# A change to a kernel

A Trainium2 kernel in raw Bass. Each change is traced through the code before it is run; then its result is given, and at the end why.

## The inputs

From the reference program:

~~~python
kernel_name = 'mk_audio_tower_d1_tok_aud1d768_r4_e335ca'
~~~

The reference program's inputs, by name, type and shape:

~~~text
x: float32 [64, 20000]
L0_tok_conv_w0: float32 [128, 1, 10]
L0_tok_ln_g0: float32 [128]
L0_tok_ln_b0: float32 [128]
L0_tok_conv_w1: float32 [128, 128, 3]
L0_tok_ln_g1: float32 [128]
L0_tok_ln_b1: float32 [128]
L0_tok_conv_w2: float32 [128, 128, 3]
L0_tok_ln_g2: float32 [128]
L0_tok_ln_b2: float32 [128]
L0_tok_conv_w3: float32 [128, 128, 3]
L0_tok_ln_g3: float32 [128]
L0_tok_ln_b3: float32 [128]
L0_tok_conv_w4: float32 [128, 128, 3]
L0_tok_ln_g4: float32 [128]
L0_tok_ln_b4: float32 [128]
L0_tok_conv_w5: float32 [128, 128, 2]
L0_tok_ln_g5: float32 [128]
L0_tok_ln_b5: float32 [128]
L0_tok_conv_w6: float32 [128, 128, 2]
L0_tok_ln_g6: float32 [128]
L0_tok_ln_b6: float32 [128]
L0_tok_fln_g: float32 [128]
L0_tok_fln_b: float32 [128]
L0_tok_proj_w: float32 [128, 192]
L0_tok_proj_b: float32 [192]
L0_attn_w_qkv: float32 [192, 576]
L0_attn_b_qkv: float32 [576]
L0_attn_w_proj: float32 [192, 192]
L0_attn_b_proj: float32 [192]
L0_ffn_Wsc: float32 [192, 4]
L0_ffn_bsc: float32 [4]
L0_ffn_W1c: float32 [4, 192, 768]
L0_ffn_b1c: float32 [4, 768]
L0_ffn_W2c: float32 [4, 768, 192]
L0_ffn_b2c: float32 [4, 192]
L0_ffn_Wsu: float32 [192, 4]
L0_ffn_bsu: float32 [4]
L0_ffn_W1u: float32 [4, 192, 768]
L0_ffn_b1u: float32 [4, 768]
L0_ffn_W2u: float32 [4, 768, 192]
L0_ffn_b2u: float32 [4, 192]
~~~

## The kernel

This version passes the check below. Parts that the changes do not touch are left out, as marked.

~~~python
from contextlib import ExitStack
import numpy as np
import concourse.bass as bass
from concourse import mybir
ALU = mybir.AluOpType
ACT = mybir.ActivationFunctionType
F32 = mybir.dt.float32
I32 = mybir.dt.int32
U32 = mybir.dt.uint32
BF16 = mybir.dt.bfloat16
AX_X = mybir.AxisListType.X
P = 128
B, SAMPLES = 64, 20000
STRIDE0, TAPS0 = 5, 10
RES0 = 16
Q = SAMPLES // (STRIDE0 * RES0)
SPAN = STRIDE0 * RES0
HALF = RES0 // 2
PITCH = 16
XR = HALF * PITCH
PAIRS = B // 2
# ... lines 22 to 24 left out
QUAD = 32
T5, T6 = 124, 62
PAD6 = 64
C, C2 = 128, 192
# ... lines 29 to 31 left out
NE, FF = 4, 768
FC = FF // P
CAP = B * T6 // NE
TAP0 = {1: 0, 2: 3, 3: 6, 4: 9, 5: 12, 6: 14, 7: 16}
NTAP = 17
TOKENS = B * T6
COMMON = (TOKENS + NE * (P - 1)) // P
UNIQUE = (TOKENS - CAP + NE * (P - 1)) // P
UNIQUE += (COMMON + UNIQUE) % 2
# ... lines 41 to 46 stand in the diff
        [(6, 0)], [(7, 0)]]
PAIRED = 3
def slots_of(unit):
# ... lines 50 to 57 left out
UNIT_AT = [u for u, unit in enumerate(UNITS + [unit for step in LAST for unit in step]) for _ in slots_of(unit)]
PAIR_TILES = np.cumsum([0] + [int(x[0] <= PAIRED) for x in SLOTS + ENDING]).tolist()
NP = PAIR_TILES[NS]
SPREAD = {4: N, 5: 2 * T5, 6: 2 * T6, 7: 2 * T6}
LAG = 8
BATCH = 6
FIRST = 2
PARTS = 3
# ... lines 66 to 70 left out
DEPTH = 4
# ... lines 72 to 79 left out
EXTRA = {0: {"early": "a4", "late": "c-2 c-1"},
         1: {"even": "c0 c1", "mid": "n-0"},
         2: {"first": "z n-1 a5", "early": "n-2", "half": "c2 y", "last": "c3 s c4 a6"},
         3: {"late": "x6", "last": "a7"},
         4: {"last": "c5"},
         5: {"first": "c6", "early": "c7 n00 n01", "late": "a8"},
         6: {"half": "c8 c9 n02", "even": "a0 b w"},
# ... lines 87 to 147 left out
def finish_order():
# ... lines 149 to 167 left out
    for step, units in enumerate(LAST):
# ... lines 169 to 178 left out
        for _ in range(min(len(todo), 2)):
# ... lines 180 to 200 left out
def columns_of(k):
    _, row, _ = batch_of(k)
    n = SPREAD.get(slot_of(k)[0], N) // 4
    if k < NS and k % NS == BESIDE:
        return row - 1, slice(BLK, BLK + n)
    return row, slice(0, n)
# ... lines 207 to 216 left out
def added_before(k):
    return PAIR_TILES[k] if k >= 0 else PAIR_TILES[k + NS] - NP
# ... lines 219 to 226 stand in the diff
        def psum(name, shape):
            return ctx.enter_context(nc.psum_tensor(name, shape, F32))
        def sem(name):
            return ctx.enter_context(nc.semaphore(name))
# ... lines 231 to 235 left out
        ps_a = psum("ps_a", [P, 512])
        l0_banks = [ps_c, ps_a, ps_w[:, 0, :], ps_w[:, 1, :]]
        up_banks = [ps_w, ps_y]
        out_banks = [ps_r, ps_c]
# ... lines 240 to 251 left out
        tri_sb = sb("tri_sb", [P, P])
# ... lines 253 to 261 left out
        sizes = [RES0 * 2 * QP, 8 * 2 * QP, 4 * 2 * QP, 2 * 2 * QP, 2 * Q, 2 * T5, 2 * T6]
# ... lines 263 to 280 left out
        starts = dict(zip(size_of, np.cumsum([at[7] + n_work] + list(size_of.values()))))
        def view(name):
            a = pool[0:views[name][0], starts[name]:starts[name] + size_of[name]]
            if len(views[name]) == 3:
                a = a.rearrange("p (a n) -> p a n", a=views[name][1])
            return a
        wcv, w0r, spread = view("wcv"), view("w0r"), view("spread")
        projw_sb, projb_sb, wqkv_sb, bkv_sb = view("projw_sb"), view("projb_sb"), view("wqkv_sb"), view("bkv_sb")
        wproj_sb, bproj_sb = view("wproj_sb"), view("bproj_sb")
        wmid = view("wmid")
        vv, y0, na, nb, c2, d2 = view("vv"), view("y0"), view("na"), view("nb"), view("c2"), view("d2")
        rstd, rest = view("rstd"), view("rest")
        hb, hp, xn, xnT, qT, kv = view("hb"), view("hp"), view("xn"), view("xnT"), view("qT"), view("kv")
        km_flat, ms_flat, oT, x2T = view("km"), view("ms"), view("oT"), view("x2T")
# ... lines 295 to 310 left out
        nout = sb("nout", [P, 2, PAD6])
# ... lines 312 to 316 left out
        def spare():
            c = next(credits)
            return credit[:, c:c + 1]
# ... lines 320 to 330 stand in the diff
        load_w = sem("load_w")
        load_x = sem("load_x")
        inited = sem("inited")
# ... lines 334 to 354 left out
        xn_ready = sem("xn_ready")
        l0_ready = sem("l0_ready")
        l0_gelu = sem("l0_gelu")
        att_ps = sem("att_ps")
        att_sb = sem("att_sb")
# ... lines 360 to 365 stand in the diff
        exp_done = sem("exp_done")
        count_ready = sem("count_ready")
        count_sum = sem("count_sum")
        placed = sem("placed")
# ... lines 370 to 377 stand in the diff
        w1_ready = sem("w1_ready")
        hid_ps = sem("hid_ps")
# ... lines 380 to 390 stand in the diff
            nonlocal o
            o += n
            return pool[:, o - n:o]
        w1_all = take(2 * NE * 2 * FF)
# ... lines 395 to 401 stand in the diff
        ntile = take(NE * PAIRS).rearrange("p (e j) -> p e j", e=NE)
        later = take(NE * TILES).rearrange("p (e j) -> p e j", e=NE)
        b2_sb = take(2 * NE * C2).rearrange("p (e n) -> p e n", e=2 * NE)
        assert o <= pool.shape[1], (o, pool.shape)
        wm = sb("wm", [P, 2, PAIRS])
        cnt = sb("cnt", [P, 8, NE])
# ... lines 408 to 417 stand in the diff
        ATT_LINKS = 7
# ... lines 419 to 426 stand in the diff
            return src[:, r % R, :, r // R:r // R + Q]
        def wide(a):
# ... lines 429 to 435 left out
        @block.sync
        def _(sp):
# ... lines 438 to 444 stand in the diff
                             (wqkv_sb[:, 0, :], wqkv[0:P, :]), (wqkv_sb[0:CB, 1, :], wqkv[P:C2, :]),
                             (bq_sb[:, 0:1], bq[0:P, :]), (bq_sb[0:CB, 1:2], bq[P:C2, :]),
# ... lines 447 to 450 left out
                sp.dma_start(dst, src).then_inc(load_w, 16)
            def load_pair(i):
                cols = xt[:, bass.ds(i * N, N)]
                for n in range(RES0):
                    r, h, j, _ = tile_of(n)
                    lo = STRIDE0 * r
                    k = min(TAPS0, SPAN - lo)
                    p0 = PITCH * j
                    sp.dma_start(xin[p0:p0 + k, h, :], cols[lo:lo + k, :]).then_inc(load_x, 16)
                    if k < TAPS0:
                        over = xt[0:TAPS0 - k, bass.ds(i * N, N)].rearrange("p (b q) -> p b q", b=2)
                        sp.dma_start(xin[p0 + k:p0 + TAPS0, h, :].rearrange("p (b q) -> p b q", b=2)[:, :, 0:Q - 1],
                                     over[:, :, 1:Q]).then_inc(load_x, 16)
            sp.wait_ge(xin_inited, 1)
            load_pair(0)
# ... lines 466 to 475 stand in the diff
                at_e = w1_all[:, e * 2 * FF:(e + 1) * 2 * FF]
                sp.dma_start(at_e[:, 0:FF], w1[e * C2:e * C2 + P, :]).then_inc(w_load, 16)
                sp.dma_start(at_e[0:CB, FF:2 * FF], w1[e * C2 + P:(e + 1) * C2, :]).then_inc(w_load, 16)
                sp.dma_start(at_e[CB:CB + 1, FF:2 * FF], b1[e:e + 1, :]).then_inc(w_load, 16)
                sp.dma_start(w2_all[:, e * FC * C2:(e + 1) * FC * C2].rearrange("p (c n) -> p c n", c=FC),
# ... lines 481 to 516 stand in the diff
            nc.gpsimd.memset(xin, 0.0).then_inc(xin_inited, 1)
            nc.gpsimd.memset(mhalf[:], -0.5)
            nc.gpsimd.memset(act0, 0.0)
            nc.gpsimd.memset(act1, 0.0)
            nc.gpsimd.memset(act2, 0.0)
            nc.gpsimd.memset(act3, 0.0)
            nc.gpsimd.memset(pool[:, at[4]:at[7]], 0.0)
# ... lines 524 to 530 stand in the diff
            def body(i, first=False):
                if not first:
                    token_rstd(i - 1, 6)
                token_rstd(i, 0)
            body(0, first=True)
            with pool_e.Fori(0, PAIRS - 1) as j:
                body(j + 1)
# ... lines 538 to 561 stand in the diff
            def attention(i, k):
                if k not in ON_SCALAR + (7,):
                    return
# ... lines 565 to 577 left out
            def l0_tile(i, n):
                r, _, _, q = tile_of(n)
# ... lines 580 to 583 left out
            def share(i, k):
                act.wait_ge(shared_ready, i * (NP // 2) + added_before(k) // 2 + 1)
                if not (isinstance(i, int) and i * NP + added_before(k) == 0):
                    act.wait_ge(added, i * NP + added_before(k))
                nc.scalar.activation(shared, ps_c[:, 0:N], ACT.Identity).then_inc(c_done, 1)
            def squares(i, k):
                T = i * NS + k
                layer, _ = slot_of(k)
# ... lines 592 to 599 left out
                if not (isinstance(T, int) and T < 2):
                    act.wait_ge(summed, T - 1)
                nc.scalar.activation(sq[:, k % 2, 0:n], ycp[:, k % YCOPIES, 0:n], ACT.Square).then_inc(sq_done, 1)
            def finish(i, k):
# ... lines 604 to 606 left out
                src = nrm[:, k % 2, 0:n].rearrange("p (b q) -> p b q", b=2)
# ... lines 608 to 624 left out
            act.wait_ge(load_w, 16 * N_WLOADS)
            for _ in range(2):
                nc.scalar.activation(spare(), mean_sb[:, 0:1], ACT.Gelu).then_inc(gelu_done, 1)
            for n in range(RES0):
                l0_tile(0, n)
            body(0, first=True)
            with act.Fori(0, PAIRS - 2) as j:
# ... lines 632 to 650 left out
            with act.Fori(0, TILES // 2) as g:
# ... lines 652 to 654 left out
        def _(dve):
            links = [0]
            def link(ins, base=0):
                links[0] += 1
                ins.then_inc(dve_seq, 1)
                dve.wait_ge(dve_seq, base + links[0])
# ... lines 661 to 665 left out
            nc.vector.memset(oT[CB:P, 1, :], 0.0)
            dve.wait_ge(inited, 1)
            dve.wait_ge(load_w, 16 * N_WLOADS)
# ... lines 669 to 674 stand in the diff
            link(nc.vector.tensor_scalar(wmean[:], wmean[:], 1.0 / C, None, ALU.mult))
            link(nc.vector.tensor_tensor(wcv[:], wcv[:], wmean[:].unsqueeze(2).to_broadcast([P, NTAP, C]), ALU.subtract))
# ... lines 677 to 679 left out
            link(nc.vector.tensor_copy(w0c[:, :, 0:TAPS0], ps_a[:, 0:TAPS0].unsqueeze(1).to_broadcast([P, HALF, TAPS0])))
            nc.vector.memset(spare(), 0.0).then_inc(w0_done, 1)
            dve.wait_ge(w0_ps, 2)
            link(nc.vector.tensor_tensor(gram[:], ps_a[0:XR, 0:XR], gmask_sb[:], ALU.mult))
            link(nc.vector.tensor_copy(w0t[:], ps_a[0:XR, P:2 * P]))
            for m in range(2):
                last = nc.vector.tensor_scalar(w0r[:, m, :], w0t[:], mmask_sb[:, m:m + 1], None, ALU.mult)
            last.then_inc(w0_done, 1)
            assert links[0] == LINK0, links
            def products(i):
                dve.wait_ge(z_ready, i + 1)
                nc.vector.tensor_tensor(prod, ps_w[0:XR, 0:2, 0:N], xin, ALU.mult).then_inc(prod_done, 1)
            def samples(i):
# ... lines 693 to 695 left out
                nc.vector.tensor_tensor(normal_of, rstd_of, samples_of, ALU.mult).then_inc(xn_ready, 1)
            def moments(src, base):
                link(nc.vector.bn_stats(st[:], src), base)
# ... lines 699 to 701 left out
            def layernorm(i, k):
                dve.wait_ge(trstd_ready, i * 2 + k // 6 + 1)
                last = nc.vector.tensor_scalar(xn[:, 0:C2], hb[:], mv[:, 0:1], trs[:], ALU.subtract, ALU.mult)
                if k == 0:
                    last = nc.vector.tensor_tensor(hp[:], hb[:], bproj_sb[:], ALU.add)
                last.then_inc(att_sb, 1)
            def attention(i, k):
                if k in ON_SCALAR:
                    return
                links[0] = LINK0 + {0: 0, 3: 3, 6: 4}.get(k, 0)
# ... lines 712 to 717 stand in the diff
                if k == 3:
                    link(nc.vector.tensor_tensor(kv[:], ps_a[:, 0:2 * C2], bkv_sb[:], ALU.add), base)
                    for b in range(2):
                        last = nc.vector.tensor_scalar(km[:, b, :], kv[:, 0:C2], bmask_sb[:, b:b + 1], None, ALU.mult)
                elif k == 4:
                    m = ps_a[:, 0:2 * C2].rearrange("p (b n) -> p b n", b=2)
                    nc.vector.tensor_tensor(ms[:, :, 0:P], m[:, :, 0:P],
                                            amask_sb[:, 0:P].unsqueeze(1).to_broadcast([P, 2, P]), ALU.mult)
# ... lines 726 to 738 stand in the diff
                    last = nc.vector.tensor_tensor(lg_flat[:, bass.ds(i * 2 * NE, 2 * NE)],
                                                   ps_a[:, 0:2 * NE], br_sb[:], ALU.add)
                last.then_inc(att_sb, 1)
            stt, ts, tt = nc.vector.scalar_tensor_tensor, nc.vector.tensor_scalar, nc.vector.tensor_tensor
            def statistics(i, batch, piece):
                Bn = i * NB + batch + 1
                n = [4 * piece]
                alone = isinstance(i, int) and i == -1
                prepared = PAIRS if isinstance(i, int) and i == PAIRS - 1 else i + 2
                count, base = (newton, 0) if alone else (stat_seq, Bn * STEPS)
                w = WIDE if batch == SAMPLES_IN and not alone else BLK
                def then(ins):
                    n[0] += 1
                    ins.then_inc(count, 1)
                    dve.wait_ge(count, base + n[0])
# ... lines 754 to 756 left out
                if piece == 0:
# ... lines 758 to 762 left out
                    then(ts(at(y0).bitcast(I32), at(vv).bitcast(I32), -0.5, float(0x5F3759DF), ALU.mult, ALU.add))
                    then(tt(at(na), at(y0), at(y0), ALU.mult))
                    then(tt(at(nb), at(na), at(vv), ALU.mult))
                elif piece == 1:
                    then(stt(at(na), at(nb), -10.0 / 3.0, at(nb), ALU.add, ALU.mult))
                    then(stt(at(d2), at(na), 5.0, at(y0), ALU.add, ALU.mult))
                    then(stt(at(na), at(d2), -0.5 * 0.375 ** 3, at(d2), ALU.mult, ALU.mult))
                    then(tt(at(c2), at(na), at(vv), ALU.mult))
                else:
                    if batch == SAMPLES_IN + 1:
                        dve.wait_ge(pbc_ready, prepared)
                    stt(at(high), at(c2), 1.5 * 0.375, at(d2), ALU.add, ALU.mult)
                    then(stt(at(rstd), at(c2), 1.5 * 0.375, at(d2), ALU.add, ALU.mult))
# ... lines 776 to 798 left out
            def add_shared(i, k, first):
# ... lines 800 to 802 left out
                nc.vector.tensor_tensor(ycp[:, k % YCOPIES, :], ps_y[:, 0 if first else 1, 0:N], shared,
                                        ALU.add).then_inc(added, 1)
            def normalise(i, k):
                T = i * NS + k
                layer, _ = slot_of(k)
# ... lines 808 to 814 left out
                nc.vector.tensor_tensor(nrm[:, k % 2, 0:n], ycp[:, k % YCOPIES, 0:n], ps_r[:, 0:n],
                                        ALU.mult).then_inc(norm_done, 1)
            def body(i, first=False, with_next=True):
                for what, k in order(first, with_next):
# ... lines 819 to 836 left out
            for piece in range(3):
                statistics(-1, SAMPLES_IN, piece)
# ... lines 839 to 844 stand in the diff
            for what, k in finish_order():
                if what == "newton":
# ... lines 847 to 857 left out
            dve.wait_ge(att_sb, ATT * (PAIRS + DEPTH) + 1)
            nc.vector.memset(spare(), 0.0).then_inc(logits_done, 1)
            steps = [0]
            def then(ins):
                steps[0] += 1
                ins.then_inc(route_seq, 1)
                dve.wait_ge(route_seq, steps[0])
            def row(r, n=1):
                return rt[:, r, 0:n * PAIRS]
            def mat(r):
                return rt[:, r, :].rearrange("p (e j) -> p e j", e=NE)
            def rep(a):
                return a.unsqueeze(1).to_broadcast([P, NE, PAIRS])
            logit = [lg[:, DEPTH:DEPTH + PAIRS, NE * u:NE * (u + 1)] for u in range(2)]
            for u in range(2):
                then(nc.vector.tensor_reduce(row(3 + u), logit[u], AX_X, ALU.max))
                then(nc.vector.tensor_tensor(mat(1 + u), logit[u].rearrange("p j e -> p e j"), rep(row(3 + u)), ALU.subtract))
                then(nc.vector.tensor_scalar(rt[:, 5 + u, :], rt[:, 1 + u, :], 0.0, None, ALU.is_equal))
            nc.vector.memset(spare(), 0.0).then_inc(shifted, 1)
            dve.wait_ge(exp_done, 1)
            for u in range(2):
                then(nc.vector.tensor_reduce(row(3 + u), mat(1 + u).rearrange("p e j -> p j e"), AX_X, ALU.add))
                then(nc.vector.reciprocal(row(7 + u), row(3 + u)))
                then(nc.vector.reciprocal(row(9 + u), row(7 + u)))
                then(nc.vector.tensor_tensor(row(9 + u), row(9 + u), row(7 + u), ALU.mult))
                then(nc.vector.tensor_copy(row(11), mat(5 + u)[:, 0, :]))
# ... lines 884 to 888 left out
            for u in range(2):
                then(nc.vector.tensor_scalar(rt[:, 5 + u, :], rt[:, 5 + u, :], valid_sb[:], None, ALU.mult))
# ... lines 891 to 904 left out
            def expert_tiles(counted):
# ... lines 906 to 908 left out
                then(nc.vector.tensor_scalar(cnt[:, 6, :], cnt[:, 6, :], 1.0 / P, None, ALU.mult))
                then(nc.vector.tensor_tensor(ntile, cnt[:, 6, :].unsqueeze(2).to_broadcast([P, NE, PAIRS]),
                                             rep(iota_sb[:, 0:PAIRS]), ALU.is_gt))
# ... lines 912 to 915 left out
            def tile_experts(u):
                base, tiles = (0, COMMON) if u == 0 else (COMMON, UNIQUE)
                for e in range(1, NE):
                    nc.vector.tensor_scalar(later[:, e, 0:tiles], iota_sb[:, 0:tiles], begin[:, e:e + 1], None, ALU.is_ge)
# ... lines 920 to 923 left out
            def token_rows(u):
                base = 0 if u == 0 else COMMON
                then(nc.vector.tensor_tensor(rt[:, a, :], rt[:, a, :], ps_a[:, 256:384], ALU.add))
                then(nc.vector.tensor_scalar(begin[:], begin[:], float(P), None, ALU.mult))
                then(nc.vector.tensor_tensor(mat(a), mat(a), begin[:].unsqueeze(2).to_broadcast([P, NE, PAIRS]), ALU.add))
# ... lines 929 to 940 stand in the diff
            tile_experts(0)
            token_rows(0)
            then(nc.vector.tensor_tensor(mat(13), mat(5), rep(row(7)), ALU.mult))
# ... lines 944 to 947 left out
            seq0 = steps[0]
            def count_above(b):
                nc.vector.tensor_tensor(cand, thr, step, ALU.add).then_inc(route_seq, 1)
                dve.wait_ge(route_seq, b * PER + (seq0 + 1))
                nc.vector.tensor_tensor(mat(14), mat(13), cand.unsqueeze(2).to_broadcast([P, NE, PAIRS]),
# ... lines 953 to 955 left out
            def next_bit(b):
                dve.wait_ge(count_sum, b + 2)
                nc.vector.scalar_tensor_tensor(ge, ps_a[:, 0:NE], float(CAP), step, ALU.is_ge, ALU.mult).then_inc(route_seq, 1)
# ... lines 959 to 961 left out
                nc.vector.tensor_scalar(step, step, 0.5, None, ALU.mult).then_inc(route_seq, 1)
                dve.wait_ge(route_seq, b * PER + (seq0 + 5))
                count_above(b + 1)
            def ties():
                tb = thr.unsqueeze(2).to_broadcast([P, NE, PAIRS])
                then(nc.vector.tensor_tensor(mat(15), mat(13), tb, ALU.is_gt))
                then(nc.vector.tensor_tensor(mat(16), mat(13), tb, ALU.is_equal))
                then(nc.vector.tensor_tensor(mat(16), mat(16), mat(5), ALU.mult))
                nc.vector.tensor_reduce(cnt[:, 4, :], mat(15), AX_X, ALU.add).then_inc(count_ready, 1)
            def tie_ranks():
                dve.wait_ge(count_sum, BITS + 2)
                then(nc.vector.tensor_scalar(cnt[:, 5, :], ps_a[:, 0:NE], -1.0, float(CAP), ALU.mult, ALU.add))
                before()
            def dropped():
                then(nc.vector.tensor_tensor(rt[:, a, :], rt[:, a, :], ps_a[:, 256:384], ALU.add))
                then(nc.vector.tensor_tensor(mat(20), mat(a), cnt[:, 5, :].unsqueeze(2).to_broadcast([P, NE, PAIRS]), ALU.is_lt))
                then(nc.vector.tensor_tensor(rt[:, 20, :], rt[:, 20, :], rt[:, 16, :], ALU.mult))
                then(nc.vector.tensor_tensor(rt[:, 15, :], rt[:, 15, :], rt[:, 20, :], ALU.add))
                then(nc.vector.tensor_reduce(row(21), mat(15).rearrange("p e j -> p j e"), AX_X, ALU.add))
                then(nc.vector.tensor_scalar(row(21), row(21), -1.0, 1.0, ALU.mult, ALU.add))
                then(nc.vector.tensor_tensor(wm[:, 1, :], wm[:, 1, :], row(21), ALU.mult))
                then(nc.vector.tensor_tensor(mat(16), mat(6), rep(row(21)), ALU.mult))
                nc.vector.memset(spare(), 0.0).then_inc(count_ready, 1)
            dve.wait_ge(small_load, 16)
            dve.wait_ge(w_load, 16 * 4 * 2 * NE)
# ... lines 987 to 993 stand in the diff
                e = dve.value_load(expert[0:1, bass.ds(t, 1)], min_val=0, max_val=2 * NE - 1)
                if free:
                    dve.wait_ge(hid_ps, 2 * t - 2)
                nc.vector.tensor_copy(w1_cur[k][:, 0, :], w1_all[:, bass.ds(e * (2 * FF), FF)])
                nc.vector.tensor_copy(w1_cur[k][0:CB + 1, 1, :],
# ... lines 999 to 1012 stand in the diff
            first_weights(0, 0, False)
            channel_major(0, 0)
# ... lines 1015 to 1019 left out
            def two_tiles(g, k1=None, k2=None, k3=None):
# ... lines 1021 to 1027 left out
                first_weights(2 * g + 4, 0)
                if k3:
                    k3()
                channel_major(2 * g + 4, 0)
                expert_rows(2 * g + 2, 0, g + 1)
            done = (BITS - EARLY) // 3
            with dve.Fori(0, done) as g:
                two_tiles(g, lambda: next_bit(3 * g + EARLY), lambda: next_bit(3 * g + (EARLY + 1)),
                          lambda: next_bit(3 * g + (EARLY + 2)))
            steps[0] += BITS * PER + 2
            two_tiles(done, None, ties, None)
            two_tiles(done + 1, tie_ranks, dropped, None)
            two_tiles(done + 2, lambda: expert_tiles(BITS + 3), lambda: tile_experts(1), lambda: token_rows(1))
            with dve.Fori(0, TILES // 2 - 2 - done - 3) as g:
                two_tiles(g + (done + 3))
            first_weights(TILES - 1, 1)
            channel_major(TILES - 1, 1)
# ... lines 1045 to 1067 stand in the diff
            pe.wait_ge(load_w, 16 * N_WLOADS)
            last = mm(ps_a[:, 0:TAPS0], center_sb[:], w0_sb[:], start=True, stop=True)
# ... lines 1070 to 1076 left out
            pe.wait_ge(inited, 1)
            def prep(i, what):
# ... lines 1079 to 1084 left out
                elif what == "psum":
                    first = isinstance(i, int) and i == 0
                    pe.wait_ge(prod_done, i + 1)
                    for h in range(2):
                        for j in range(4):
                            last = mm(ps_v[QUAD * j:QUAD * (j + 1), 0:BLK], rmask_sb[:, HALF * (1 - h):HALF * (1 - h) + QUAD],
                                      prod[:, h, j * BLK:(j + 1) * BLK], start=(first and h == 0), stop=(first and h == 1))
                    last.then_inc(psum_ready, 1)
                elif what == "pbc":
                    if isinstance(i, int) and i == 0:
# ... lines 1095 to 1104 left out
            def l0_group(i, g, u, att_read):
                if g == 0:
                    pe.wait_ge(xn_ready, i + 1)
# ... lines 1108 to 1113 left out
                for n in range(GROUPS * g, GROUPS * (g + 1)):
                    _, h, j, q = tile_of(n)
                    rows = slice(QUAD * q, QUAD * (q + 1))
                    last = mm(l0_banks[q][:, 0:N], w0r[rows, j % 2, :], xnorm[rows, h, :], start=True, stop=True)
                last.then_inc(l0_ready, 1)
            def need(i, layer, r, k):
                count = source(layer, r, k)
                if layer == 1:
                    pe.wait_ge(l0_gelu, i * RES0 + count)
                elif not isinstance(i, int) or i * NS + count > 2:
                    pe.wait_ge(gelu_done, i * NS + count)
# ... lines 1125 to 1155 left out
            def single(i, k, evicted):
                layer, _ = slot_of(k)
                n = SPREAD[layer]
                if layer == 4:
                    rows = [(t, act3[:, t % 2, :, t // 2:t // 2 + Q]) for t in (0, 2, 1)]
                elif layer == 5:
                    rows = [(t, act4[:, :, t:t + 2 * T5 - 1:2]) for t in range(2)]
                elif layer == 6:
                    rows = [(t, act5[:, :, t:t + 2 * T6 - 1:2]) for t in range(2)]
                else:
                    rows = [(0, act6.rearrange("p (b q) -> p b q", b=2))]
# ... lines 1167 to 1173 left out
            def colsum(i, k):
                batch, place_in, slots = batch_of(k)
                row, cols = columns_of(k)
# ... lines 1177 to 1187 left out
            def bcast(i, k):
                batch, _, _ = batch_of(k)
                row, cols = columns_of(k)
# ... lines 1191 to 1293 left out
            def count_masks(n):
                pe.wait_ge(count_ready, n)
                mm(ps_a[:, 128:256], ones_pp[:], rt[:, 16, :], start=True, stop=True)
                mm(ps_a[:, 256:384], tri_sb[:], rt[:, 16, :], start=True, stop=True).then_inc(count_sum, 1)
# ... lines 1298 to 1307 left out
            pe.wait_ge(placed, 1)
            def transpose(t, k, turn):
                pe.wait_ge(x_load[k], 16 * turn + 16)
                pe.wait_ge(xt_sb, t + 1)
                nc.tensor.transpose(ps_v[:, 0:P], xt_tok[k][:, 0:P], id_sb[:])
                nc.tensor.transpose(ps_v[0:CB, P:2 * P], xt_tok[k][:, P:C2], id_sb[:]).then_inc(xt_ps, 1)
            def up(t, k):
                pe.wait_ge(xt_sb, t + 2)
# ... lines 1316 to 1323 left out
            def down(t, k):
                e = pe.value_load(expert[0:1, bass.ds(t, 1)], min_val=0, max_val=2 * NE - 1)
                pe.wait_ge(hid_sb, 2 * t + 2)
                pe.wait_ge(y_sb, t + 1)
# ... lines 1328 to 1350 left out
            done = (BITS - EARLY) // 3
# ... lines 1352 to 1354 left out
            two_tiles(done)
            two_tiles(done + 1, count_ties, None, None)
            two_tiles(done + 2, lambda: count_masks(BITS + 4), None, None)
            with pe.Fori(0, half - 4 - done) as g:
                two_tiles(g + (done + 3))
            pe.wait_ge(placed, 2)
            with pe.Fori(0, TILES // 2 - 1 - half) as g:
                two_tiles(g + (half - 1))
            up(TILES - 2, 0)
            transpose(TILES - 1, 1, TILES // 2 - 1)
            down(TILES - 3, 1)
            up(TILES - 1, 1)
            down(TILES - 2, 0)
            down(TILES - 1, 1)
_OUT = (B, T6, C2)
def _constants():
    f = np.float32
    p = np.arange(P)
    ident = np.eye(P, dtype=f)
    rows, taps = np.arange(XR) // PITCH, np.arange(XR) % PITCH
    amask = np.zeros((P, C2), f)
    amask[:, 0:P] = (p[:, None] // HEAD == p[None, :] // HEAD) * HEAD ** -0.5
    amask[0:CB, P:] = amask[0:CB, 0:CB]
    quad, row = np.divmod(np.arange(4 * BATCH), BATCH)
    select = ((p[:, None] // QUAD == quad[None, :]) & (p[:, None] % QUAD // PARTS == row[None, :])).astype(f)
    return {
        "ident": ident,
        "center": (ident - f(1.0 / P)).astype(f),
        "ones": np.ones((P, P), f),
        "onesc": np.tile(((np.arange(64) >= 27) & (np.arange(64) < 27 + PARTS)).astype(f) / f(P), (P, 1)),
        "gmask": ((rows[:, None] == rows[None, :]) / P).astype(f),
        "rmask": (rows[:, None] + SAMPLE_ROW + HALF == np.arange(5 * HALF)[None, :]).astype(f),
        "mmask": ((rows[:, None] % 2 == np.arange(2)[None, :]) & (taps[:, None] < TAPS0)).astype(f),
        "amask": amask,
        "valid": (p % PAD6 < T6).astype(f)[:, None].copy(),
        "bmask": ((p[:, None] // PAD6 == np.arange(2)[None, :]) & (p[:, None] % PAD6 < T6)).astype(f),
        "tri": (p[:, None] < p[None, :]).astype(f),
        "iota": np.tile(np.arange(PAIRS + 2, dtype=f), (P, 1)),
        "ids": (np.arange(PAIRS)[None, :] * P + p[:, None]).astype(f),
# ... lines 1394 to 1399 stand in the diff
    import concourse.bacc as bacc
    from concourse.bass_utils import run_bass_kernel_spmd
    a = {k: np.asarray(v) for k, v in inputs.items()}
    tok, att, ffn = "L0_tok_", "L0_attn_", "L0_ffn_"
    arrays = {
        "xt": a["x"].reshape(B, Q, SPAN).transpose(2, 0, 1).reshape(SPAN, B * Q),
        "w0": a[tok + "conv_w0"][:, 0, :],
        "wc": np.concatenate([a[f"{tok}conv_w{i}"].transpose(1, 2, 0) for i in range(1, 7)], axis=1),
        "aff": np.stack([np.stack([a[f"{tok}ln_{c}{i}"] for i in range(7)] + [a[f"{tok}fln_{c}"]], axis=1)
                         for c in "gb"], axis=1),
# ... lines 1410 to 1412 left out
        "wr": np.concatenate([a[ffn + "Wsc"], a[ffn + "Wsu"]], axis=1),
        "br": np.concatenate([a[ffn + "bsc"], a[ffn + "bsu"]]),
        "w1": np.concatenate([a[ffn + "W1c"], a[ffn + "W1u"]]).reshape(2 * NE * C2, FF),
        "b1": np.concatenate([a[ffn + "b1c"], a[ffn + "b1u"]]).reshape(2 * NE, FF),
        "w2": np.concatenate([a[ffn + "W2c"], a[ffn + "W2u"]]).reshape(2 * NE * FF, C2),
        "b2": np.concatenate([a[ffn + "b2c"], a[ffn + "b2u"]]).reshape(-1),
        **_constants(),
    }
    arrays = {f"in_{k}": np.ascontiguousarray(v) for k, v in arrays.items()}
# ... lines 1422 to 1430 stand in the diff
~~~

## The check

Each version is built for the chip and then run in the instruction-level simulator with its race detector on. The run must end, and the outputs must be finite and agree with the reference within bounds. A version can fail by a data race, a semaphore race, a deadlock, NaN or inf, wrong values, a read of memory that it has not written, or a refusal by the build. The simulator fills memory that was never written with NaN and refuses most reads of bytes that still belong to an earlier tile.

## Change 1, to the kernel above

~~~diff
--- before.py
+++ after.py
@@ -41,6 +41,8 @@
 TILES = COMMON + UNIQUE
 ROWS = TILES * P
 TRASH = [ROWS, ROWS + PAIRS * P]
+ROW = C2 + 2
+SKIPPED = 1 << 20
 UNITS = [(1, 0), (2, 0), (2, 2), (4, 0), (6, 0), (1, 2), (1, 4), (1, 6), (3, 0), (5, 0), (7, 0)]
 TURN = {1: 0, 2: 1, 3: 1, 4: 2, 5: 2, 6: 3, 7: 3}
 LAST = [[(2, 0), (2, 2), (4, 0), (6, 0)], [(3, 0), (5, 0), (7, 0)], [(4, 0), (6, 0)], [(5, 0), (7, 0)],
@@ -219,8 +221,8 @@
 def unit_at(k):
     return UNIT_AT[k] if k >= 0 else UNIT_AT[k + NS] - NU
 def audio_tower(nc, xt, w0, wc, aff, projw, projb, wqkv, bq, bkv, wproj, bproj, wr, br, w1, b1, w2, b2,
-                ident, center, ones, onesc, gmask, rmask, mmask, amask, valid, bmask, tri, iota, ids, select, spread_rows, partm,
-                xs_dram, yc_dram, yu_dram, out):
+                ident, center, ones, onesc, gmask, rmask, mmask, amask, valid, bmask, tri, iota, ids, select, spread_rows, out_ids, partm,
+                xs_dram, out):
     with ExitStack() as ctx:
         def sb(name, shape, dt=F32):
             return ctx.enter_context(nc.sbuf_tensor(name, shape, dt))
@@ -320,11 +322,9 @@
         tv = sb("tv", [P, 1])
         trs = sb("trs", [P, 1])
         NT = PAIRS + DEPTH
-        h2 = sb("h2", [P, PAIRS, C2])
-        x2 = sb("x2", [P, PAIRS, C2])
+        x2 = sb("x2", [P, PAIRS, ROW])
         lg = sb("lg", [P, NT, 2 * NE])
         x2_flat = x2[:].rearrange("p j n -> p (j n)")
-        h2_flat = h2[:].rearrange("p j n -> p (j n)")
         def place(j):
             return (j + DEPTH) % PAIRS
         lg_flat = lg[:].rearrange("p j n -> p (j n)")
@@ -360,6 +360,7 @@
         tvar_ready = sem("tvar_ready")
         trstd_ready = sem("trstd_ready")
         dve_seq = sem("dve_seq")
+        h2_stored = sem("h2_stored")
         logits_done = sem("logits_done")
         route_seq = sem("route_seq")
         shifted = sem("shifted")
@@ -370,8 +371,7 @@
         cleared = sem("cleared")
         w_load = sem("w_load")
         scattered = [sem("scattered_c"), sem("scattered_u")]
-        gathered_c = sem("gathered_c")
-        gathered_u = [sem(f"gathered_u{q}") for q in range(4)]
+        row_read = [sem("row_read0"), sem("row_read1")]
         x_load = [sem("x_load0"), sem("x_load1")]
         xt_ps = sem("xt_ps")
         xt_sb = sem("xt_sb")
@@ -380,11 +380,9 @@
         hid_sb = sem("hid_sb")
         down_ps = sem("down_ps")
         y_sb = sem("y_sb")
-        y_store = [sem("y_store0"), sem("y_store1")]
-        mixed_c = sem("mixed_c")
-        mixed_u = sem("mixed_u")
+        row_sum = sem("row_sum")
+        row_stored = [sem("row_stored0"), sem("row_stored1")]
         small_load = sem("small_load")
-        stored = sem("stored")
         block = ctx.enter_context(nc.Block())
         o = 0
         def take(n):
@@ -395,7 +393,9 @@
         w2_all = take(2 * NE * FC * C2)
         w1_cur = [take(2 * FF).rearrange("p (c f) -> p c f", c=2) for _ in range(2)]
         hid = [take(FF).rearrange("p (f n) -> p f n", f=FC) for _ in range(2)]
-        xt_tok = [take(C2) for _ in range(2)]
+        xt_tok = [take(ROW) for _ in range(2)]
+        h_tok = [take(C2) for _ in range(2)]
+        meta = take(2 * TILES)
         xt_ch = [take(2 * P).rearrange("p (a n) -> p a n", a=2) for _ in range(2)]
         y_tok = [take(C2) for _ in range(2)]
         rt = take(24 * PAIRS * NE).rearrange("p (r n) -> p r n", r=24)
@@ -408,10 +408,10 @@
         begin = sb("begin", [P, NE])
         iota_sb = sb("iota_sb", [P, PAIRS + 2])
         ids_sb = sb("ids_sb", [P, PAIRS])
+        out_ids_sb = sb("out_ids_sb", [P, PAIRS])
         dest = sb("dest", [P, 2, PAIRS], U32)
-        src = sb("src", [P, 2, PAIRS], U32)
         expert = sb("expert", [P, TILES], I32)
-        zrow = h2[:, 0, :]
+        zrow = x2[:, PAIRS - 1, :]
         HID_BANKS = [(0, 4), (4, FC)]
         half = COMMON // 2
         LINK0 = 7
@@ -419,8 +419,11 @@
         BITS = 27
         STEPS = 11
         EARLY = 12
-        N_WLOADS = 33
-        yu = w1_all[:, 0:PAIRS * C2].rearrange("p (j n) -> p j n", j=PAIRS)
+        N_WLOADS = 34
+        out_rows = out.rearrange("b t n -> (b t) n")
+        out_pairs = out.rearrange("(j b) t n -> j b t n", b=2)
+        def h2_of(n):
+            return n * ATT_LINKS + LINK0 + 5
         def tile(layer, r):
             src = {1: act0, 2: act1, 3: act2}[layer]
             R = {1: 16, 2: 8, 3: 4}[layer]
@@ -438,7 +441,7 @@
             for dst, src in [(id_sb[:], ident), (mean_sb[:], onesc), (gmask_sb[:], gmask), (rmask_sb[:], rmask),
                              (mmask_sb[:], mmask), (ones_pp[:], ones), (center_sb[:], center), (amask_sb[:], amask),
                              (valid_sb[:], valid), (bmask_sb[:], bmask),
-                             (tri_sb[:], tri), (iota_sb[:], iota), (ids_sb[:], ids),
+                             (tri_sb[:], tri), (iota_sb[:], iota), (ids_sb[:], ids), (out_ids_sb[:], out_ids),
                              (select_col[:], select), (spread, spread_rows.rearrange("p (a c) -> p a c", a=4)), (partm_sb[:], partm), (wcv[:, 0:TAP0[7], :], wc), (wcv[:, TAP0[7], :], ident),
                              (w0_sb[:], w0), (aff_sb[:], aff),
                              (projw_sb[:], projw), (projb_sb[:], projb.partition_broadcast(P)),
@@ -466,10 +469,21 @@
             sp.wait_ge(inited, 1)
             for c in range(0, TILES, 2):
                 sp.dma_start(xs_dram[c * P:(c + 2) * P, :].rearrange("(a p) n -> p a n", p=P),
-                             zrow.unsqueeze(1).to_broadcast([P, 2, C2])).then_inc(cleared, 16)
-            with sp.Fori(0, PAIRS - 1) as i:
+                             zrow.unsqueeze(1).to_broadcast([P, 2, ROW])).then_inc(cleared, 16)
+            def store_h2(j):
+                sp.wait_ge(dve_seq, h2_of(j + DEPTH))
+                for b in range(2):
+                    sp.dma_start(out_pairs[bass.ds(j, 1), b, :, :].rearrange("j t n -> (j t) n"),
+                                 hb[PAD6 * b:PAD6 * b + T6, :]).then_inc(h2_stored, 16)
+            with sp.Fori(0, DEPTH + 1) as i:
                 sp.wait_ge(xn_ready, i + 1)
                 load_pair(i + 1)
+            with sp.Fori(0, PAIRS - DEPTH - 2) as j:
+                store_h2(j)
+                sp.wait_ge(xn_ready, j + (DEPTH + 2))
+                load_pair(j + (DEPTH + 2))
+            for j in range(PAIRS - DEPTH - 2, PAIRS):
+                store_h2(j)
             sp.wait_ge(logits_done, 1)
             sp.dma_start(b2_sb.rearrange("p e n -> p (e n)"), b2.partition_broadcast(P)).then_inc(small_load, 16)
             for e in range(2 * NE):
@@ -481,36 +495,20 @@
                              w2[e * FF:(e + 1) * FF, :].rearrange("(c p) n -> p c n", p=P)).then_inc(w_load, 16)
             def load_tile(row, k):
                 sp.dma_start(xt_tok[k], xs_dram[bass.ds(row, P), :]).then_inc(x_load[k], 16)
-            def store_tile(t, k, rows):
-                rows, row = (yc_dram, t * P) if rows == "common" else (yu_dram, (t - COMMON) * P)
-                sp.dma_start(rows[bass.ds(row, P), :], y_tok[k]).then_inc(y_store[k], 16)
-            def steps(g, rows):
+            def steps(g):
                 for k in range(2):
-                    sp.wait_ge(xt_ps, 2 * g + (k + 1))
+                    sp.wait_ge(xt_sb, 2 * g + (k + 2))
                     load_tile((2 * g + 2 + k) * P, k)
-                    if rows[k]:
-                        sp.wait_ge(y_sb, 2 * g + (k + 2))
-                        store_tile(2 * g + (k - 1), 1 - k, rows[k])
             sp.wait_ge(scattered[0], 16 * PAIRS)
             for k in range(2):
                 load_tile(k * P, k)
-            steps(0, (None, "common"))
-            with sp.Fori(0, half - 2) as g:
-                steps(g + 1, ("common", "common"))
+            with sp.Fori(0, half - 1) as g:
+                steps(g)
             sp.wait_ge(scattered[1], 16 * PAIRS)
-            steps(half - 1, ("common", "common"))
-            steps(half, ("common", "unique"))
-            with sp.Fori(0, UNIQUE // 2 - 2) as g:
-                steps(g + (half + 1), ("unique", "unique"))
-            for t in range(TILES - 3, TILES):
-                sp.wait_ge(y_sb, t + 3)
-                store_tile(t, t % 2, "unique")
-            for q in range(8):
-                sp.wait_ge(mixed_u, (q + 1) * 4)
-                for b in range(2):
-                    sp.dma_start(out[4 * q:4 * q + 4, b, :, :].rearrange("j t n -> t j n"),
-                                 h2[PAD6 * b:PAD6 * b + T6, place(4 * q):place(4 * q) + 4, :]).then_inc(stored, 16)
-            sp.wait_ge(stored, 16 * 16)
+            with sp.Fori(0, TILES // 2 - half) as g:
+                steps(g + (half - 1))
+            for k in range(2):
+                sp.wait_ge(row_stored[k], 16 * (TILES // 2 + 1))
         XLOADS = RES0 + 1
         @block.gpsimd
         def _(pool_e):
@@ -524,7 +522,9 @@
             nc.gpsimd.memset(nout[:], 0.0)
             nc.gpsimd.memset(xn, 0.0)
             nc.gpsimd.memset(ms_flat, 0.0)
-            nc.gpsimd.memset(zrow, 0.0).then_inc(inited, 1)
+            nc.gpsimd.memset(x2[:, PAIRS - 1, 0:C2], 0.0)
+            nc.gpsimd.memset(x2[:, PAIRS - 1, C2 + 1:ROW], 0.0)
+            nc.gpsimd.memset(x2[:, PAIRS - 1, C2:C2 + 1].bitcast(I32), SKIPPED).then_inc(inited, 1)
             def token_rstd(i, k):
                 pool_e.wait_ge(tvar_ready, i * 2 + k // 6 + 1)
                 nc.gpsimd.tensor_tensor(trs[:], tv[:], mhalf[:, 0:1], ALU.pow).then_inc(trstd_ready, 1)
@@ -538,24 +538,44 @@
             for what, k in finish_order():
                 if what == "att" and k[1] in (0, 6):
                     token_rstd(PAIRS - 1 + k[0], k[1])
-            pool_e.wait_ge(cleared, 16 * TILES // 2)
             offset = bass.IndirectOffsetOnAxis
-            for u in range(2):
-                pool_e.wait_ge(placed, u + 1)
-                for j in range(PAIRS):
-                    nc.gpsimd.indirect_dma_start(xs_dram, offset(ap=dest[:, u, j:j + 1], axis=0), x2[:, place(j), :],
-                                                 None).then_inc(scattered[u], 16)
-            pool_e.wait_ge(scattered[1], 16 * PAIRS)
+            def scatter(u, j):
+                nc.gpsimd.indirect_dma_start(xs_dram, offset(ap=dest[:, u, j:j + 1], axis=0), x2[:, place(j), :],
+                                             None).then_inc(scattered[u], 16)
+            def row_of(t):
+                return offset(ap=meta[:, 2 * t:2 * t + 1].bitcast(U32), axis=0)
+            def read_rows(t):
+                pool_e.wait_ge(xt_sb, t + 2)
+                pool_e.wait_ge(y_sb, t + 1)
+                nc.gpsimd.indirect_dma_start(h_tok[t % 2], None, out_rows, row_of(t), bounds_check=B * T6 - 1,
+                                             oob_is_err=False).then_inc(row_read[t % 2], 16)
+            def store_rows(t):
+                pool_e.wait_ge(y_sb, t + 3)
+                nc.gpsimd.indirect_dma_start(out_rows, row_of(t), y_tok[t % 2], None, bounds_check=B * T6 - 1,
+                                             oob_is_err=False).then_inc(row_stored[t % 2], 16)
+            pool_e.wait_ge(placed, 1)
+            for j in range(PAIRS):
+                scatter(0, j)
+            pool_e.wait_ge(h2_stored, 32 * (PAIRS + DEPTH + 1))
+            for t in range(COMMON):
+                read_rows(t)
+                if t >= 2:
+                    store_rows(t - 2)
+                if t >= COMMON - 8:
+                    if t == COMMON - 8:
+                        pool_e.wait_ge(placed, 2)
+                    for j in range(4):
+                        scatter(1, 4 * (t - COMMON + 8) + j)
+            for t in range(COMMON - 2, COMMON):
+                store_rows(t)
             for k in range(2):
-                pool_e.wait_ge(y_store[k], 16 * (COMMON // 2 + 1))
-            for j in range(PAIRS):
-                nc.gpsimd.indirect_dma_start(x2[:, place(j), :], None, yc_dram,
-                                             offset(ap=src[:, 0, j:j + 1], axis=0)).then_inc(gathered_c, 16)
-            for k in range(2):
-                pool_e.wait_ge(y_store[k], 16 * (TILES // 2 + 1))
-            for j in range(PAIRS):
-                nc.gpsimd.indirect_dma_start(yu[:, j, :], None, yu_dram,
-                                             offset(ap=src[:, 1, j:j + 1], axis=0)).then_inc(gathered_u[j // 8], 16)
+                pool_e.wait_ge(row_stored[k], 16 * (COMMON // 2 + 1))
+            for t in range(COMMON, TILES):
+                read_rows(t)
+                if t >= COMMON + 2:
+                    store_rows(t - 2)
+            for t in range(TILES - 2, TILES):
+                store_rows(t)
         ON_SCALAR = (1, 2, 5)
         @block.scalar
         def _(act):
@@ -669,6 +689,7 @@
             nc.vector.memset(spare(), 0.0).then_inc(att_sb, 1)
             for _ in range(YCOPIES):
                 nc.vector.memset(spare(), 0.0).then_inc(norm_done, 1)
+            nc.vector.memset(spare(), 0.0).then_inc(h2_stored, 32 * (DEPTH + 1))
             nc.vector.tensor_copy(select_sb[:], select_col[:].unsqueeze(2).to_broadcast([P, 4 * BATCH, P]))
             link(nc.vector.memset(w0c[:], 0.0))
             link(nc.vector.tensor_reduce(wmean[:], wcv[:], AX_X, ALU.add))
@@ -712,6 +733,7 @@
                 base = i * ATT_LINKS
                 dve.wait_ge(att_ps, i * ATT + k + 1)
                 if k == 0:
+                    dve.wait_ge(h2_stored, i * 32 + 32)
                     link(nc.vector.tensor_tensor(hb[:], ps_a[:, 0:C2], projb_sb[:], ALU.add), base)
                     moments(hb[:], base)
                     return
@@ -726,13 +748,11 @@
                     last = nc.vector.tensor_tensor(ms[0:CB, :, P:C2], m[0:CB, :, P:C2],
                                                    amask_sb[0:CB, P:C2].unsqueeze(1).to_broadcast([CB, 2, CB]), ALU.mult)
                 elif k == 6:
-                    here = bass.ds((i % PAIRS if isinstance(i, int) else i) * C2, C2)
-                    nc.vector.tensor_tensor(h2_flat[:, here], ps_a[:, 0:C2], hp[:], ALU.add)
                     link(nc.vector.tensor_tensor(hb[:], ps_a[:, 0:C2], hp[:], ALU.add), base)
                     moments(hb[:], base)
                     return
                 elif k == 7:
-                    here = bass.ds((i % PAIRS if isinstance(i, int) else i) * C2, C2)
+                    here = bass.ds((i % PAIRS if isinstance(i, int) else i) * ROW, C2)
                     nc.vector.tensor_copy(x2_flat[:, here], xn[:, 0:C2])
                     return
                 else:
@@ -839,6 +859,7 @@
             samples(0)
             body(0, first=True)
             dve.wait_ge(cleared, 16 * TILES // 2)
+            nc.vector.tensor_copy(x2[:, :, C2].bitcast(I32), out_ids_sb[:].bitcast(I32))
             with dve.Fori(0, PAIRS - 2) as j:
                 body(j + 1)
             body(PAIRS - 1, with_next=False)
@@ -929,12 +950,14 @@
                 then(nc.vector.tensor_tensor(rt[:, a, :], rt[:, a, :], rt[:, 16, :], ALU.mult))
                 then(nc.vector.tensor_reduce(row(20), mat(a).rearrange("p e j -> p j e"), AX_X, ALU.add))
                 then(nc.vector.tensor_reduce(row(22), mat(16).rearrange("p e j -> p j e"), AX_X, ALU.add))
-                then(nc.vector.tensor_copy(src[:, u, :], row(20)))
                 then(nc.vector.tensor_scalar(row(22), row(22), -1.0, 1.0, ALU.mult, ALU.add))
                 then(nc.vector.scalar_tensor_tensor(row(23), ids_sb[:], float(TRASH[u] - base * P), row(22), ALU.add, ALU.mult))
                 then(nc.vector.scalar_tensor_tensor(row(23), row(23), float(base * P), row(20), ALU.add, ALU.add))
                 then(nc.vector.tensor_copy(dest[:, u, :], row(23)))
-                nc.vector.memset(spare(), 0.0).then_inc(placed, 1)
+                if u == 1:
+                    dve.wait_ge(scattered[0], 16 * PAIRS)
+                nc.vector.tensor_copy(x2[:, DEPTH:PAIRS, C2 + 1], wm[:, u, 0:PAIRS - DEPTH])
+                nc.vector.tensor_copy(x2[:, 0:DEPTH, C2 + 1], wm[:, u, PAIRS - DEPTH:PAIRS]).then_inc(placed, 1)
             then(nc.vector.tensor_copy(rt[:, 16, :], rt[:, 5, :]))
             nc.vector.memset(spare(), 0.0).then_inc(count_ready, 1)
             expert_tiles(1)
@@ -987,7 +1010,8 @@
             for k in range(2):
                 nc.vector.memset(xt_ch[k][CB:CB + 1, 1, :], 1.0)
                 nc.vector.memset(spare(), 0.0).then_inc(y_sb, 1)
-                nc.vector.memset(spare(), 0.0).then_inc(y_store[k], 16)
+                nc.vector.memset(spare(), 0.0).then_inc(row_stored[k], 16)
+                nc.vector.memset(h_tok[k], 0.0)
             nc.vector.memset(spare(), 0.0).then_inc(xt_sb, 1)
             b2_flat = b2_sb.rearrange("p e n -> p (e n)")
             def first_weights(t, k, free=True):
@@ -999,14 +1023,20 @@
                                       w1_all[0:CB + 1, bass.ds(e * (2 * FF) + FF, FF)]).then_inc(w1_ready, 1)
             def channel_major(t, k):
                 dve.wait_ge(xt_ps, t + 1)
+                nc.vector.tensor_copy(meta[:, bass.ds(2 * t, 2)], xt_tok[k][:, C2:ROW])
                 nc.vector.tensor_copy(xt_ch[k][:, 0, :], ps_v[:, 0:P])
                 nc.vector.tensor_copy(xt_ch[k][0:CB, 1, :], ps_v[0:CB, P:2 * P]).then_inc(xt_sb, 1)
             def expert_rows(t, k, turn):
                 e = dve.value_load(expert[0:1, bass.ds(t, 1)], min_val=0, max_val=2 * NE - 1)
+                weight = meta[:, bass.ds(2 * t + 1, 1)]
+                dve.wait_ge(row_read[k], 16 * turn + 16)
+                nc.vector.scalar_tensor_tensor(h_tok[k], b2_flat[:, bass.ds(e * C2, C2)], weight, h_tok[k],
+                                               ALU.mult, ALU.add).then_inc(row_sum, 1)
                 dve.wait_ge(down_ps, t + 1)
-                dve.wait_ge(y_store[k], 16 * turn + 16)
-                nc.vector.tensor_tensor(y_tok[k], out_banks[k][:, 0:C2], b2_flat[:, bass.ds(e * C2, C2)],
-                                        ALU.add).then_inc(y_sb, 1)
+                dve.wait_ge(row_stored[k], 16 * turn + 16)
+                dve.wait_ge(row_sum, t + 1)
+                nc.vector.scalar_tensor_tensor(y_tok[k], out_banks[k][:, 0:C2], weight, h_tok[k],
+                                               ALU.mult, ALU.add).then_inc(y_sb, 1)
             count_above(0)
             with dve.Fori(0, EARLY) as b:
                 next_bit(b)
@@ -1045,23 +1075,6 @@
             expert_rows(TILES - 3, 1, TILES // 2 - 2)
             expert_rows(TILES - 2, 0, TILES // 2 - 1)
             expert_rows(TILES - 1, 1, TILES // 2 - 1)
-            wm_flat = wm[:].rearrange("p u j -> p (u j)")
-            dve.wait_ge(gathered_c, 16 * PAIRS)
-            for first, count in ((0, PAIRS - DEPTH), (PAIRS - DEPTH, DEPTH)):
-                with dve.Fori(0, count) as j:
-                    hrow = h2_flat[:, bass.ds((j + place(first)) * C2, C2)]
-                    nc.vector.scalar_tensor_tensor(hrow, x2_flat[:, bass.ds((j + place(first)) * C2, C2)],
-                                                   wm_flat[:, bass.ds(j + first, 1)],
-                                                   hrow, ALU.mult, ALU.add).then_inc(mixed_c, 1)
-            dve.wait_ge(mixed_c, PAIRS)
-            yu_flat = yu.rearrange("p j n -> p (j n)")
-            for q in range(8):
-                dve.wait_ge(gathered_u[q // 2], 16 * 8)
-                with dve.Fori(0, 4) as j:
-                    hrow = h2_flat[:, bass.ds((j + place(4 * q)) * C2, C2)]
-                    nc.vector.scalar_tensor_tensor(hrow, yu_flat[:, bass.ds((j + 4 * q) * C2, C2)],
-                                                   wm_flat[:, bass.ds(j + (PAIRS + 4 * q), 1)],
-                                                   hrow, ALU.mult, ALU.add).then_inc(mixed_u, 1)
         @block.tensor
         def _(pe):
             mm = nc.tensor.matmul
@@ -1394,6 +1407,8 @@
         "select": select,
         "spread_rows": np.concatenate([(p[:, None] % 64 - QUAD * j - SAMPLE_ROW == rows[None, :] + HALF * h).astype(f)
                                        for h in range(2) for j in range(2)], axis=1),
+        "out_ids": np.where(p[:, None] % PAD6 < T6, (2 * np.roll(np.arange(PAIRS), DEPTH)[None, :] + p[:, None] // PAD6) * T6
+                            + p[:, None] % PAD6, SKIPPED).astype(np.int32).view(f),
         "partm": -np.stack([p % QUAD % PARTS >= 1, p % QUAD % PARTS >= 2], axis=1).astype(f),
     }
 def kernel(**inputs):
@@ -1422,9 +1437,7 @@
     nc = bacc.Bacc("TRN2", target_bir_lowering=False, num_devices=1)
     args = [nc.dram_tensor(k, v.shape, mybir.dt.from_np(v.dtype), kind="ExternalInput").ap() for k, v in arrays.items()]
     out = nc.dram_tensor("out_dram", _OUT, F32, kind="ExternalOutput").ap()
-    xs_dram = nc.dram_tensor("xs_dram", (ROWS + 2 * PAIRS * P, C2), F32).ap()
-    yc_dram = nc.dram_tensor("yc_dram", (COMMON * P, C2), F32).ap()
-    yu_dram = nc.dram_tensor("yu_dram", (UNIQUE * P, C2), F32).ap()
-    audio_tower(nc, *args, xs_dram, yc_dram, yu_dram, out.rearrange("(j b) t n -> j b t n", b=2))
+    xs_dram = nc.dram_tensor("xs_dram", (ROWS + 2 * PAIRS * P, ROW), F32).ap()
+    audio_tower(nc, *args, xs_dram, out)
     r = run_bass_kernel_spmd(nc, [arrays], core_ids=[0])
     return r.results[0]["out_dram"]
~~~

### Trace

1. The diff, hunk by hunk.
 - Constants: `ROW = C2 + 2` (194) and `SKIPPED = 1 << 20`.
 - Arguments: `out_ids` is added; `yc_dram` and `yu_dram` go.
 - SBUF: `h2` and `src` go; `x2` is widened to ROW; `out_ids_sb`, `h_tok` and `meta` are new; `zrow` becomes `x2[:, PAIRS - 1, :]`.
 - Semaphores: `h2_stored`, `row_read`, `row_sum` and `row_stored` replace the gather and mix ones; N_WLOADS is 34.
 - SP: clears rows of ROW, adds `store_h2` interleaved with `load_pair`, loads tiles without row stores.
 - Pool: memsets of zrow, scatters, row gathers from `out_rows`, row scatters back.
 - DVE: a seed of `h2_stored`, a wait at k == 0, only `hb` at k == 6, an id column, a weight column, `meta` copies, two fused sums per tile; the final mixing loops go.
 - Host: `out_ids`, and `xs_dram` with ROW columns.

2. Sizes. TOKENS = 3968 and CAP = 992, so COMMON = 4476 // 128 = 34; UNIQUE = 3484 // 128 = 27, made 28 because 61 is odd; TILES = 62, half = 17. The `take` growth is a few hundred floats; `h2` frees 24 KiB per partition. One DMA is added to the weight list, and N_WLOADS rises by one. Space is no concern.

3. Ids and weights. `place(j)` puts pair 0 in slot 4. `np.roll(np.arange(32), 4)[4]` is 0, so the ids agree. `x2[:, DEPTH:PAIRS, C2 + 1]` takes `wm[:, u, 0:28]` and slots 0 to 3 take 28 to 31, which agrees. `SKIPPED` exceeds the bound 3967, and 2^20 is exact in fp32. For u = 1 the weight is rewritten only after `dve.wait_ge(scattered[0], 16 * PAIRS)`, so the first scatters have finished reading x2.

4. Do the clears read a slot the DVE has changed? The id copy follows `dve.wait_ge(cleared, 16 * TILES // 2)`: 31 DMAs of 16 give 496, and the wait is for 496. That closes it.

5. The expert loop on buffers. `xt_sb` starts at 1, `y_sb` at 2, `row_stored[k]` at 16. `read_rows(0)` waits for xt_sb 2, which is meta of tile 0 copied, and y_sb 1. For t = 20 it waits for y_sb 21, which is tiles 0 to 18 done, so h_tok[0] is free. `expert_rows` at turn 10 waits for `row_read[0]` 176, which is eleven gathers. y_tok is guarded by `row_stored[k]` at 16 * turn + 16. SP's last wait is 16 * 32 for each parity: one seed plus 31 stores.

6. The changeover between common and unique. SP loads tiles 2 to 33 in 16 trips, then waits for all of scattered[1]. Pool issues the last four scatters at t = 33, after y_sb 34, that is tiles 0 to 31. The printed tail order `transpose(TILES - 1...)`, `down(TILES - 3...)` shows tile t - 2 going down after tile t is transposed, and tile 31 needs only tile 33. Tile 33 is already loaded, so no cycle arises here. Before the unique reads Pool waits for `16 * (COMMON // 2 + 1)` = 288 on both semaphores, so the read-modify-write of `out` is ordered.

7. The counts of `store_h2`. h2_of(4) = 28 + 7 + 5 = 40. In attention k == 6, `links[0]` starts at LINK0 + 4 and the `hb` link makes LINK0 + 5, so 40 is exactly the write of hb for index 4 (pair 0). The seed is 32 * 5 = 160; attention 5 at k == 0 waits for 192, the seed plus both stores of pair 0. Counts agree.

8. Can SP always reach the next load in time? The old SP loop waited only for `xn_ready` before `load_pair(i + 1)`. Now the first loop loads pairs 1 to 5; then trip j = 0 runs `store_h2(0)`, which waits for dve_seq 40, and only afterwards `load_pair(6)`.

9. Which body performs attention (4, 6)? `EXTRA` has a0 at tile 6 and a4, a5, a6, a7, a8 at tiles 0 to 5. So a6 in a body belongs to the previous index. Pool's body agrees: `token_rstd(i - 1, 6)` precedes `token_rstd(i, 0)`, and the finish has to supply the 6 of index 31. Attention (4, 6) therefore runs in body 5, at tile 2 "last".

10. Which body needs pair 6? `prepared` is `i + 2`, and `samples(0)` stands before `body(0)`, so body i prepares pair i + 1. Body 5 prepares pair 6. In `EXTRA` the preparation reads as z, y, s, b, w, matching the flow z matmul, `products`, psum, pbc, `samples`; the dispatch itself is left out. z stands at tile 2 "first" and y at tile 2 "half"; a6 stands at tile 2 "last".

11. The cycle by hand. In body 5 the DVE reaches `products(6)` and waits at `dve.wait_ge(z_ready, i + 1)` for 7. The z matmul needs xin holding pair 6. Those loads are behind `sp.wait_ge(dve_seq, h2_of(4))` on SP. dve_seq is at most 39 until attention (4, 6), which follows `products(6)` in the DVE's stream. Could an earlier instruction bring it to 40? Index 3 ends at 7 + 28 = 35, and index 4's earlier links end at 39, so nothing else supplies it. An engine's stream does not skip a blocked wait. SP, PE and DVE then wait on each other.

12. Would the earlier trips hide it? Pairs 1 to 5 are loaded with only `xn_ready`, so bodies 0 to 4 run and the stop comes at body 5. With the load ahead of its store, as the dependencies need, no cycle would form; the printed order is the reverse.

13. One further place: the last hb store. DVE and SP reuse pool bytes after `logits_done` without waiting for the final `h2_stored`; only Pool waits for 32 * 37. Whether hb overlaps those takes depends on offsets left out, so it stays a possible race, met later.

14. Weighing. The cycle of step 11 holds on every schedule, given that z and y are the preparation of the next pair, and it is met in body 5, well before the possible hb reuse. The row arithmetic and expert loop close. The forecast is a hang.

Verdict before the run: it deadlocks (chance of passing: 17 in 100).

### Result

The version deadlocked.

~~~text
DeadlockException: Deadlock detected!
simulate(): machine quiescent with 9 timeline(s) still parked — deadlock:
  Core 0: PE waits for SP, SP waits for DVE, DVE waits for PE.
  The program has branches, so an instruction said to be still to come may never run.
  Core 0: PE is stuck at I-8368 (FusedRegOps, just before kernel.py:1096): load_x (Sem101) is 1632 and must be >= 1904. SP I-262 (DMACopy, kernel.py:462) would add 16, but comes 6 instructions after I-8209, where SP is stuck; 16 more instructions would add to it.
  Core 0: SP is stuck at I-8209 (FusedRegOps, just before kernel.py:476): dve_seq (Sem131) is 39 and must be >= 40. DVE I-2558 (TensorTensor, kernel.py:751) adds 1 on each pass of its loop, and DVE is stuck in that loop at I-2530; 44 more instructions would add to it.
  Core 0: DVE is stuck at I-2530 (TensorTensor, kernel.py:712): z_ready (Sem119) is 6 and must be >= 7. PE I-5466 (Matmult, kernel.py:1096) adds 1 on each pass of its loop, and PE is stuck in that loop at I-8368.
  Core 0: ACT is stuck at I-1522 (Activation, kernel.py:593): att_ps (Sem127) is 41 and must be >= 42. PE I-5332 (Matmult, kernel.py:1232) adds 1 on each pass of its loop, and PE is stuck in that loop at I-8368; 58 more instructions would add to it.
  Core 0: PL is stuck at I-488 (Te
~~~

## Trying a fix

Step 11 found it: `dve_seq` 39 of 40 holds SP before pair 6's load, `load_x` 1632 of 1904 holds PE, `z_ready` 6 of 7 holds DVE. Load must precede store. Step 13's unguarded last `hb` store also needs a wait before `logits_done`.

~~~diff
--- before.py
+++ after.py
@@ -480,7 +480,7 @@
                 load_pair(i + 1)
             with sp.Fori(0, PAIRS - DEPTH - 2) as j:
-                store_h2(j)
                 sp.wait_ge(xn_ready, j + (DEPTH + 2))
                 load_pair(j + (DEPTH + 2))
+                store_h2(j)
             for j in range(PAIRS - DEPTH - 2, PAIRS):
                 store_h2(j)
@@ -877,4 +877,5 @@
                 elif what == "att":
                     attention(PAIRS - 1 + k[0], k[1])
+            dve.wait_ge(h2_stored, 32 * (PAIRS + DEPTH + 1))
             dve.wait_ge(att_sb, ATT * (PAIRS + DEPTH) + 1)
             nc.vector.memset(spare(), 0.0).then_inc(logits_done, 1)
~~~

Pair 6 now loads on `xn_ready` 6, before `store_h2(0)`. The store still precedes the next `hb` write, which waits for it. The added DVE wait is 1184: seed 160 plus 64 stores of 16, all issued before SP waits for `logits_done`, so it closes no cycle. The later row gathers and sums have not run yet and may hide another fault. A pass is likelier than not. Chance of passing: 72 in 100.

The patched version stopped with an error in the simulator.

~~~text
RuntimeError: Attempt to update semaphore #156 row_stored0 in software dma but it must start at 0 and instead its value is 16
~~~

### A second try, on top of the first

The first cause was right: the cycle is gone, and the run reached the first `store_rows`, a fault the deadlock had hidden. That DMA is issued on Pool, a software DMA, and its semaphore `row_stored0` must be 0 at first use. The change has the DVE seed `row_stored[k]` with 16 before the expert loop, as the old code did for `y_store`, whose DMAs SP issued. `row_stored1` has the same seed. `h2_stored` is seeded too, but only SP's DMAs raise it; `row_read` and `scattered` have no printed seed. A repair has to drop both seeds and take 16 from every wait that counted them: `16 * turn` on the DVE, with none at turn 0; 272 on Pool, from 17 common stores per parity; 496 on SP, from 31 stores.

~~~diff
--- before.py
+++ after.py
@@ -509,5 +509,5 @@
                 steps(g + (half - 1))
             for k in range(2):
-                sp.wait_ge(row_stored[k], 16 * (TILES // 2 + 1))
+                sp.wait_ge(row_stored[k], 16 * (TILES // 2))
         XLOADS = RES0 + 1
         @block.gpsimd
@@ -570,5 +570,5 @@
                 store_rows(t)
             for k in range(2):
-                pool_e.wait_ge(row_stored[k], 16 * (COMMON // 2 + 1))
+                pool_e.wait_ge(row_stored[k], 16 * (COMMON // 2))
             for t in range(COMMON, TILES):
                 read_rows(t)
@@ -1012,5 +1012,4 @@
                 nc.vector.memset(xt_ch[k][CB:CB + 1, 1, :], 1.0)
                 nc.vector.memset(spare(), 0.0).then_inc(y_sb, 1)
-                nc.vector.memset(spare(), 0.0).then_inc(row_stored[k], 16)
                 nc.vector.memset(h_tok[k], 0.0)
             nc.vector.memset(spare(), 0.0).then_inc(xt_sb, 1)
@@ -1035,5 +1034,6 @@
                                                ALU.mult, ALU.add).then_inc(row_sum, 1)
                 dve.wait_ge(down_ps, t + 1)
-                dve.wait_ge(row_stored[k], 16 * turn + 16)
+                if not (isinstance(turn, int) and turn == 0):
+                    dve.wait_ge(row_stored[k], 16 * turn)
                 dve.wait_ge(row_sum, t + 1)
                 nc.vector.scalar_tensor_tensor(y_tok[k], out_banks[k][:, 0:C2], weight, h_tok[k],
~~~

Both semaphores now start at 0, and only Pool's stores raise them. At turn n the wait covers the n earlier stores of that parity, so `y_tok[k]` stays guarded; turn 0 has none to await. Totals agree: 17 and 31 stores per parity. No wait asks for more stores than before, so no new cycle forms. The changeover and the rest of the expert loop have not been shown to run, which is the remaining risk. Chance of passing: 77 in 100.

The patched version passed the check.

The run confirms that load before store opens the ring and that unseeded `row_stored` counts suit Pool's DMAs; it was not run on a chip. The patch cures both faults. "also needs a wait" is a guess at left-out `hb` offsets. It gives up any overlap of routing with the last stores. `h2_stored` is still seeded before its first DMA, which SP issues.

## Why change 1 failed

The deciding rule comes from the message and the code: each of the three engines waits on an increment queued behind the next engine's wait. Before the change SP's loop waited only for `xn_ready` ahead of each load, and no store stood in that loop. The Trainium skill's page on hangs names an unsatisfiable set of semaphore waits as a usual cause, so a chip would hang too (not run).

The second fault has its own rule. The Trainium skill's page on DMA asks that a DMA's semaphore be 0 at its first DMA use, and the simulator refuses a software DMA that breaks this. Before the change the seeded `y_store` was raised by DMAs from SP, while Pool's gathers and scatters used semaphores with no printed seed. Moving the row stores to Pool while keeping the seed brought the refusal. The check accepted the seed of `h2_stored`, whose DMAs SP issues, but the page words its rule for a DMA's semaphore in general.

The trace in hindsight. The forecast of a hang was right, and step 11 decided it. Step 10 rested on left-out dispatch, which the first result bears out, as it does step 12's account that bodies 0 to 4 run. The patched version bears out step 12's remark that no cycle forms with the load ahead of its store.

Step 14 held that the expert loop closes, and the first try's run shows otherwise. Step 5 counted the seed of 16 in `row_stored[k]` correctly but did not ask whether a semaphore raised by Pool's DMAs may start there. The patched version passes with the changeover of step 6, in which Pool's wait for 288 became 272 once the seed was gone.

Step 13's doubt about the final `hb` stores is left open here: the patched version adds a wait for them, and the offsets are left out.

To carry over. When a wait for a later pipeline stage is put into a queue ahead of other work, such as a store ahead of prefetch loads, check that the producer it waits for does not, through the other engines, need the work issued behind it. Also check that a semaphore raised by Pool's DMAs is 0 at its first DMA use, above all when its DMAs move to Pool.
